# A change to a kernel

A Trainium2 kernel in raw Bass. Each change is traced through the code before it is run; then its result is given, and at the end why.

## The inputs

From the reference program:

~~~python
kernel_name = 'mk_adaln_d1_jaxref_r4_58890e'
_drawn_inputs = setup_inputs
def setup_inputs(seed: int=0):
    np.random.seed(seed)
    _w = jnp.asarray
    def _L0_attn_setup():
        import jax, jax.numpy as jnp
        import numpy as np
        B, T, EMB, HEADS = (4, 512, 256, 16)
        CHUNK = EMB // HEADS
        key = jax.random.key(seed)
        kx, kq, kk, kv, ku = jax.random.split(key, 5)
        s = CHUNK ** (-0.5)
        return {'x': jax.random.normal(kx, (B, T, EMB), jnp.float32), 'Wq': jax.random.normal(kq, (CHUNK, CHUNK), jnp.float32) * s, 'Wk': jax.random.normal(kk, (CHUNK, CHUNK), jnp.float32) * s, 'Wv': jax.random.normal(kv, (CHUNK, CHUNK), jnp.float32) * s, 'Wu': jax.random.normal(ku, (EMB, EMB), jnp.float32) * EMB ** (-0.5), 'bu': jnp.zeros((EMB,), jnp.float32)}
    _L0_attn_in = _L0_attn_setup()
    def _L0_ffn_setup():
        import jax, jax.numpy as jnp
        import numpy as np
        E = 16
        K = 4
        NG = 4
        TG = 2
        SCALE = 2.5
        NORM_TOPK = True
        H = 256
        I = 128
        SH_I = I * 2
        B, S = (2, 512)
        key = jax.random.key(seed)
        ks = jax.random.split(key, 9)
        def w(k, shape, fan_in):
            return jax.random.normal(k, shape, jnp.float32) * (1.0 / np.sqrt(fan_in))
        return {'hidden_states': jax.random.normal(ks[0], (B, S, H), jnp.float32), 'gate_w': w(ks[1], (E, H), H), 'gate_bias': jnp.zeros((E,), jnp.float32), 'Wg': w(ks[2], (E, I, H), H), 'Wu': w(ks[3], (E, I, H), H), 'Wd': w(ks[4], (E, H, I), I), 'Ws_g': w(ks[5], (SH_I, H), H), 'Ws_u': w(ks[6], (SH_I, H), H), 'Ws_d': w(ks[7], (H, SH_I), SH_I)}
    _L0_ffn_in = _L0_ffn_setup()
    _L0_c = _w((lambda *s: np.random.randn(*s).astype(np.float32) * 0.05)(1, 256))
    _L0_wmod = _w((lambda *s: np.random.randn(*s).astype(np.float32) * 0.05)(256, 6 * 256) * 256 ** (-0.5))
    _d = {'L0_attn_x': _L0_attn_in['x'], 'L0_attn_Wq': _L0_attn_in['Wq'], 'L0_attn_Wk': _L0_attn_in['Wk'], 'L0_attn_Wv': _L0_attn_in['Wv'], 'L0_attn_Wu': _L0_attn_in['Wu'], 'L0_attn_bu': _L0_attn_in['bu'], 'L0_ffn_gate_w': _L0_ffn_in['gate_w'], 'L0_ffn_gate_bias': _L0_ffn_in['gate_bias'], 'L0_ffn_Wg': _L0_ffn_in['Wg'], 'L0_ffn_Wu': _L0_ffn_in['Wu'], 'L0_ffn_Wd': _L0_ffn_in['Wd'], 'L0_ffn_Ws_g': _L0_ffn_in['Ws_g'], 'L0_ffn_Ws_u': _L0_ffn_in['Ws_u'], 'L0_ffn_Ws_d': _L0_ffn_in['Ws_d'], 'L0_c': _L0_c, 'L0_wmod': _L0_wmod}
    _x0 = _d['L0_attn_x']
    _d['L0_attn_x'] = jax.random.normal(jax.random.fold_in(jax.random.key(seed), 1), (1, 4096, 256), dtype=_x0.dtype)
    del _x0
    return _d
def setup_inputs(seed=0):
    import zlib
    import numpy as np
    out = dict(_drawn_inputs(seed))
    spreads = {'L0_attn_bu': (0.0, 0.1), 'L0_ffn_gate_bias': (0.0, 0.1)}
    factors = {}
    for name, (base, spread) in spreads.items():
        noise = np.random.default_rng([zlib.crc32(name.encode()), seed]).standard_normal(out[name].shape)
        drawn = base * np.exp(spread * noise) if base else spread * noise
        out[name] = jnp.asarray(drawn.astype(out[name].dtype))
    for name, factor in factors.items():
        out[name] = (out[name] * factor).astype(out[name].dtype)
    return out
~~~

## The kernel

This version passes the check below. Parts that the changes do not touch are left out, as marked.

~~~python
from contextlib import ExitStack
import concourse.bass as bass
from concourse import mybir
F32 = mybir.dt.float32
F32R = mybir.dt.float32r
BF16 = mybir.dt.bfloat16
I32 = mybir.dt.int32
ALU = mybir.AluOpType
ACT = mybir.ActivationFunctionType
AX_X = mybir.AxisListType.X
P = 128
T = 4096
# ... lines 13 to 17 left out
BW = 512
NB = T // BW
# ... lines 20 to 34 left out
I = 128
# ... lines 36 to 42 left out
def row_of_ones(eng, t, slot, g):
    row = RG * g + ROWS
    return eng.dma_start(t["K"][slot][row:row + 1, :, :].rearrange("a p (m n) -> a (p m) n", n=BW).bitcast(F32),
                         t["ones"][0:1, :].unsqueeze(1).broadcast_to([1, HG // 2 * NB, BW]))
def load_k(eng, t, d, G, c0, c1, which):
    for ab in range(2):
        for part in range(3):
            load_k_part(eng, t, d, G, ab, part, c0, c1, which)
def load_k_part(eng, t, d, G, ab, part, c0, c1, which):
    rows = d["ks"][part % 2, HG * C * G:HG * C * (G + 1), c0:c1]
    r0 = RG * ab + C * part
    eng.dma_start(t["K"][G % 2][r0:r0 + C, :, c0:c1].bitcast(F32),
                  rows.rearrange("(p g c) n -> g c p n", g=2, c=C)[ab]).then_inc(which, 16)
def load_q(eng, t, d, n):
    G, j = BLOCKS[n]
    for ab in range(2):
        for part in range(3):
            rows = d["qs"][part // 2, HG * C * G:HG * C * (G + 1), j * BW:(j + 1) * BW]
# ... lines 61 to 63 left out
def prepare(nc, t, d):
    with ExitStack() as ctx:
        def sb(name, shape, dt):
            return ctx.enter_context(nc.sbuf_tensor(name, shape, dt))
        def sem(name):
            return ctx.enter_context(nc.semaphore(name))
# ... lines 70 to 80 left out
        V = t["V"]
# ... lines 82 to 102 left out
        s_pool, s_const, s_dve = sem("pool_chain"), sem("constants"), sem("dve_chain")
# ... lines 104 to 111 left out
        with nc.Block() as block:
            @block.sync
            def _(sp):
# ... lines 115 to 153 left out
            def _(pool):
# ... lines 155 to 168 left out
                pool.memset(half[:, :], -0.5).then_inc(s_const, 1)
                pool.wait_ge(s_const, 1)
# ... lines 171 to 179 left out
                link(pool.memset(t["idh"][:, :, :], 0.0))
                select(t["idh"][:, 0, :], ALU.not_equal, 1.0, 0, [[-1, P]], 1)
                select(t["idh"][:, 1, :], ALU.not_equal, 1.0, RG, [[-1, P]], 1)
                select(t["idh"][:, 1, :], ALU.not_equal, 1.0, -RG, [[-1, P]], 1)
                power(2)
                link(pool.memset(t["maskh"][:, 0, :], 0.0))
                select(t["maskh"][:, 0, :], ALU.is_ge, MASKED, 0, [[-1, P]], 1)
# ... lines 187 to 190 left out
                link(pool.tensor_tensor(t["maskh"][:, 1, :], swap[:, 0, :], swap[:, 1, :], ALU.add))
                power(3)
            @block.vector
            def _(dve):
# ... lines 195 to 199 left out
                dve.wait_ge(s_const, 1)
# ... lines 201 to 273 left out
            def _(act):
# ... lines 275 to 286 left out
                    for i in range(2):
                        ins = act.activation(
                            V[:, :, 2 * e + i, :].rearrange("p g (a c) -> p g a c", c=VC)[:, :, :, 0:C],
                            vps[:, i * D:(i + 1) * D].rearrange("p (g a c) -> p g a c", g=NG4, c=C), ACT.Copy)
                    ins.then_inc(s_vc, 1)
                act.wait_ge(s_v1, 1)
                modulated(0)
                for c, (b, s, w) in enumerate(chunks):
                    if s == 0 and w == 0 and b + 1 < NB:
                        modulated(b + 1)
                    act.wait_ge(s_qk, c + 1)
                    if c >= PR:
                        act.wait_ge(s_store[c % PR], 16 * (c // PR))
                    act.activation(hl[:, c % PR, 0, :], qk[c % QKR][:, :], ACT.Copy).then_inc(s_hi, 1)
                    if s == 0:
                        values(c)
            @block.tensor
            def _(pe):
                def columns(j0, j1):
                    for j in range(j0, j1):
                        for s in range(NS):
                            ins = pe.matmul(modp[:, j:j + 1], wmod[:, s, j * P:(j + 1) * P], scol[:, s:s + 1],
                                            start=(s == 0), stop=(s == NS - 1))
                    return ins
                pe.wait_ge(s_silu, 1)
                pe.wait_ge(s_wm, 16)
                columns(0, 4).then_inc(s_modp, 1)
                pe.wait_ge(s_const, 1)
                pe.wait_ge(s_wbd, 1)
                def turn(b):
                    pe.wait_ge(s_xn, TPB * (b + 1))
                    for s in range(NS):
                        if b:
                            pe.wait_ge(s_hT, NS * (b - 1) + s + 1)
                        for i in range(TPB):
                            ins = pe.transpose(tp[s][:, i * P:(i + 1) * P],
                                               xn[:, b % 2, i, s * P:(s + 1) * P], t["identf"][:, :])
                        ins.then_inc(s_tp, 1)
                def values(e):
                    if e:
                        pe.wait_ge(s_vc, e)
                    for i in range(2):
                        n = 2 * e + i
                        for s in range(NS):
                            ins = pe.matmul(vps[:, i * D + s * P:i * D + (s + 1) * P],
                                            hT[:, n // TPB, s, n % TPB * P:(n % TPB + 1) * P],
                                            wbd[:, 2, :], start=True, stop=True)
                    ins.then_inc(s_vp, 1)
                def gate_columns():
                    pe.wait_ge(s_wm2, 16)
                    pe.wait_ge(s_mod, 1)
                    pe.wait_ge(s_wide, 1)
                    for s in range(NS):
                        pe.matmul(tp[1][:, :], scolb[:, s, :], wmod[:, s, 3 * D:5 * D], start=(s == 0),
                                  stop=(s == NS - 1))
                    for s in range(NS):
                        pe.matmul(tp[0][:, 0:D], scolb[:, s, :], wmod[:, s, 5 * D:6 * D], start=(s == 0),
                                  stop=(s == NS - 1))
                    for s in range(NS):
                        ins = pe.matmul(modp[0:1, 16:16 + D], scol[:, s:s + 1], wmod[:, s, 2 * D:3 * D],
                                        start=(s == 0), stop=(s == NS - 1))
                    ins.then_inc(s_modp, 1)
                turn(0)
                for c, (b, s, w) in enumerate(chunks):
                    if s == 0 and w == 0:
                        if b + 1 < NB:
                            turn(b + 1)
                        pe.wait_ge(s_hT, 2 * b + 2)
                    if s == 1 and b == 1 and w == 0:
                        gate_columns()
                    if c >= QKR:
                        pe.wait_ge(s_lo, c - QKR + 1)
                    pe.matmul(qk[c % QKR][:, :], wbd[:, w, :], hT[:, b, s, :],
                              start=True, stop=True).then_inc(s_qk, 1)
                    if s == 0:
                        values(c)
                pe.wait_ge(s_mod, 2)
                pe.matmul(modp[:, :], ones1[:, :], grow[:, :], start=True, stop=True).then_inc(s_bc, 1)
PAIRS = HG // 2
QR = 6
# ... lines 367 to 372 stand in the diff
        return wide + narrow
    return wide[:2] + [k for pair in zip(narrow, wide[2:]) for k in pair] + wide[2 + len(narrow):]
BLOCKS = [(G, j) for G in range(NG4) for j in (range(NB) if G % 2 == 0 else range(NB - 1, -1, -1))]
STEPS = [(G, j, k) for G, j in BLOCKS for k in key_order(j)]
FIRST = [i for i, step in enumerate(STEPS) if i == 0 or STEPS[i - 1][:2] != step[:2]]
LAST = [i - 1 for i in FIRST[1:]] + [len(STEPS) - 1]
NUMBER = {gj: n for n, gj in enumerate(BLOCKS)}
PIECES = ((0, BW), (BW, 4 * BW), (4 * BW, T))
def query_start(j, k):
    return max(0, k - TPB * j) * P
def halves(s):
    c0 = query_start(*STEPS[s][1:])
    return [(max(c0, h), h + BW // 2) for h in (0, BW // 2) if c0 < h + BW // 2]
PIECES_BEFORE = [sum(len(halves(i)) for i in range(s)) for s in range(len(STEPS) + 1)]
DIAGONALS_BEFORE = [sum(k >= TPB * j for G, j, k in STEPS[:s]) for s in range(len(STEPS) + 1)]
def attention_order():
    jobs = []
    for n, (G, j) in enumerate(BLOCKS):
        own = [(n, p, r, c, BW if c < j else (r + 1) * P) for r in range(TPB) for c in range(j + 1)
               for p in range(PAIRS)]
        jobs += [(x, i == 0, i == len(own) - 1) for i, x in enumerate(own)]
    upto = [sum(PAIRS * TPB * (j + 1) for G, j in BLOCKS[:n + 1]) for n in range(len(BLOCKS))]
    marks = [(FIRST[n] - 3.0, upto[n]) for n in range(len(BLOCKS)) if n <= NB or n >= 3 * NB]
    def target(now):
        for (s0, c0), (s1, c1) in zip(marks, marks[1:]):
            if now < s1:
                return c0 + (c1 - c0) * max(0.0, now - s0) / (s1 - s0)
        return marks[-1][1]
    pieces = [(s, h) for s in range(len(STEPS)) for h in range(len(halves(s)))]
    events, turned, closed = [], [], []
    ring, sent, asked, weighed = [0], [0], [0], [0]
    def ask(finished):
        while asked[0] < min(len(BLOCKS), finished + QR):
            events.append(("Q", asked[0]))
            asked[0] += 1
    def scores(now, most=len(jobs)):
        until = sent[0] + most
        while sent[0] < min(until, len(jobs)) and target(now) >= sent[0] + 1 - 1e-6:
            x, first, last = jobs[sent[0]]
            if x[0] >= asked[0]:
                return
            events.append(("S", (ring[0], x, first)))
            ring[0] += 1
            sent[0] += 1
            if last:
                events.append(("NM", x[0]))
                turned.append((now + 1.0, x[0]))
    def closing(now):
        before = len(events)
        while turned and turned[0][0] <= now:
            n = turned.pop(0)[1]
            events.extend([("MT", (ring[0], n)), ("M", n)])
            ring[0] += 1
        while closed and closed[0][0] <= now:
            events.append(("YO", (ring[0], closed.pop(0)[1])))
            ring[0] += 1
        return 1 if len(events) > before and now >= FIRST[NB] else len(jobs)
    def weigh(now, upto_piece):
        while weighed[0] < upto_piece:
            s, h = pieces[weighed[0]]
            events.append(("PV", (s, h)))
            weighed[0] += 1
            if s in LAST and h == len(halves(s)) - 1:
                events.append(("OD", LAST.index(s)))
                closed.append((now + 2.0, LAST.index(s)))
    cut_at = [s for n, (G, j) in enumerate(BLOCKS) for s in range(FIRST[n] + 9, FIRST[n] + TPB * (j + 1) - 2, 5)]
    cut_at = cut_at[:3 * U]
    assert len(cut_at) == 3 * U
    asked[0] = 3
    scores(0)
    closing(1.0)
    ask(0)
    for s, (G, j, k) in enumerate(STEPS):
        if 0 <= s - 16 < 6:
            events.append(("K", (1, s - 16, None)))
        for G2 in (2, 3):
            first = LAST[NUMBER[(G2 - 2, 7 if G2 == 2 else 0)]] + 4
            if 0 <= s - first < 6:
                events.append(("K", (G2, s - first, None)))
        if s % 4 == 1 and 0 <= s // 4 - 6 < FILLS:
# ... lines 453 to 474 left out
def attend(nc, t, d):
    with ExitStack() as ctx:
        def sb(name, shape, dt):
            return ctx.enter_context(nc.sbuf_tensor(name, shape, dt))
        def sem(name):
            return ctx.enter_context(nc.semaphore("at_" + name))
        t["K"].append(sb("K1", [P, PAIRS, T], F32R))
        K, Q = t["K"], t["Q"]
        V, idh, maskh = t["V"], t["idh"], t["maskh"]
# ... lines 484 to 492 left out
        S = [ctx.enter_context(nc.psum_tensor(f"S{i}", [P, 2, BW], F32)) for i in range(S_RING)]
# ... lines 494 to 496 left out
        s_k = [None] + [sem(f"k{G}_in") for G in range(1, NG4)]
        s_q = t["s_q"]
        s_m = [sem(f"m_in{i}") for i in range(2)]
        s_ones, s_zero = t["s_ones"], sem("o_zero")
        s_full, s_free, s_nm = sem("s_full"), sem("s_free"), sem("nm_full")
        s_st, s_exp, s_pv, s_od, s_y = sem("st_full"), sem("exp_done"), sem("pv_done"), sem("od_done"), sem("y_chain")
        s_tri = sem("triangle_cleared")
        s_pad, s_pads = sem("pad_made"), sem("pads_out")
        s_wl, s_wp, s_ws = sem("w_in"), sem("w_parts"), sem("w_out")
        events = attention_order()
        ring_of = {(kind, e[1]): e[0] for kind, e in events if kind in ("MT", "YO")}
        def needs(eng):
            reached = {}
            def need(name, which, value):
                if value > reached.get(name, 0):
                    reached[name] = value
                    eng.wait_ge(which, value)
            return need
        def units_before(n):
            return HG * (LAST[n] + 1)
        with nc.Block() as block:
            @block.sync
            def _(sp):
                need = needs(sp)
                for g in range(2):
                    row_of_ones(sp, t, 1, g).then_inc(s_ones[1], 16)
                for kind, e in events:
                    if kind == "K":
                        G, i, _ = e
                        if G > 1:
                            need("st", s_st, HG * (TPB * NB * (NB + 1) // 2) * (G - 1))
                        load_k_part(sp, t, d, G, i // 3, i % 3, 0, T, s_k[G])
                    elif kind == "Q":
                        if e >= QR:
                            need("st", s_st, units_before(e - QR))
                        load_q(sp, t, d, e)
                    elif kind == "M":
                        need("free", s_free, ring_of[("MT", e)] + 1)
                        for ab in range(2):
                            row = RG * ab + ROWS
                            sp.dma_start(
                                Q[row:row + 1, e % QR, :, :].rearrange("a p (r q) -> a (p r) q", q=P).bitcast(F32),
                                mrow[PAIRS * TPB * ab:PAIRS * TPB * (ab + 1), e % 2, :].bitcast(F32)
                            ).then_inc(s_m[e % 2], 16)
                    elif kind == "PF":
                        need("pad", s_pad, 2)
                        c0 = NG * (e % TPB)
                        sp.dma_start(d["lists"][e * P:(e + 1) * P, :], pad[:, c0:c0 + XW]).then_inc(s_pads, 16)
                    elif kind == "WL":
                        need("wp", s_wp, 3 * e)
                        sp.dma_start(wraw[:, :], d["wcat"][e // 3][:, e % 3 * D:e % 3 * D + D]).then_inc(s_wl, 16)
                    elif kind == "WS":
                        need("wp", s_wp, 3 * e + 3)
                        for i, name in enumerate(("whi", "wlo")):
                            sp.dma_start(d[name][e // 3][:, e % 3 * D:e % 3 * D + D], wcut[:, i, :].bitcast(F32)
                                         ).then_inc(s_ws, 16)
                need("ws", s_ws, 32 * 3 * U)
                need("pads", s_pads, 16 * FILLS)
            @block.gpsimd
            def _(pool):
                need = needs(pool)
                pool.memset(pad[:, 0:D + E], 0.0).then_inc(s_pad, 1)
                pool.iota(pad[:, D + E:D + E + TPB * NG], [[P, TPB], [0, NG]], base=2 * T, channel_multiplier=1,
                          allow_small_or_imprecise_dtypes=True).then_inc(s_pad, 1)
                for kind, e in events:
                    if kind == "WP":
                        need("wl", s_wl, 16 * (e + 1))
                        need("ws", s_ws, 32 * e)
                        if e % 3 == 2:
                            pool.tensor_tensor(wraw[:, :], wraw[:, :], t["gbB"][:, :], ALU.mult).then_inc(s_wp, 1)
                            need("wp", s_wp, 3 * e + 1)
                        pool.tensor_copy(wcut[:, 0, :], wraw[:, :]).then_inc(s_wp, 1 + (e % 3 < 2))
                        need("wp", s_wp, 3 * e + 2)
                        pool.tensor_tensor(wcut[:, 1, :], wraw[:, :], wcut[:, 0, :], ALU.subtract).then_inc(s_wp, 1)
                    elif kind == "ST" and e[1] == 1:
                        s = e[0]
                        G, j, k = STEPS[s]
                        if k >= TPB * j:
                            c0 = query_start(j, k)
                            need("exp", s_exp, HG * (s + 1))
                            tri = prob[:, s % NP, :, c0:c0 + P]
                            pool.affine_select(out=tri, in_=tri, compare_op=ALU.is_ge, fill=0.0, base=0,
                                               pattern=[[0, HG], [1, P]], channel_multiplier=-1).then_inc(s_tri, 1)
# ... lines 580 to 585 stand in the diff
                        G, j = BLOCKS[n]
                        if first:
                            need(f"q{n % QR}", s_q[n % QR], 16 * 6 * (n // QR + 1))
                            if G:
                                need(f"k{G}", s_k[G], 16 * 6)
                        if G == 0:
                            i = 0 if c == 0 else 1 if c < 4 else 2
                            need(f"piece{i}", s_piece[i], 16 * 6)
                        need("free", s_free, slot - S_RING + 1)
                        out = S[slot % S_RING]
                        diag = c == j
                        for ab in range(2):
                            g = slice(RG * ab, RG * ab + ROWS)
                            ins = pe.matmul(out[:, ab, 0:w], Q[g, n % QR, p, r * P:(r + 1) * P],
                                            K[G % 2][g, p, c * BW:c * BW + w], start=True, stop=not diag)
                        if diag:
                            for h in range(2):
                                for ab in range(2):
                                    g = slice(RG * ab, RG * (ab + 1))
# ... lines 605 to 610 stand in the diff
                        n = NUMBER[(G, j)]
                        if s in FIRST and p == 0:
                            need(f"m{n % 2}", s_m[n % 2], 16 * 2 * (n // 2 + 1))
                            need(f"ones{G % 2}", s_ones[G % 2], 16 * 2)
                        u = HG * s + 2 * p
                        need("exp", s_exp, u - ST_BANKS + 2)
                        c0 = query_start(j, k)
                        for ab in range(2):
                            g = slice(RG * ab, RG * ab + SROWS)
                            pe.matmul(ST[(u + ab) % ST_BANKS][:, c0:BW], K[G % 2][g, p, k * P:(k + 1) * P],
                                      Q[g, n % QR, p, c0:BW], start=True, stop=True).then_inc(s_st, 1)
                    elif kind == "PV":
                        s, h = e
                        G, j, k = STEPS[s]
                        if s in FIRST:
                            need("zero", s_zero, 1)
                            need("od", s_od, NUMBER[(G, j)])
                        if k >= TPB * j:
                            need("tri", s_tri, DIAGONALS_BEFORE[s + 1])
                        else:
                            need("exp", s_exp, HG * (s + 1))
                        c0, c1 = halves(s)[h]
                        for a in range(HG):
                            ins = pe.matmul(O[32 * a:32 * a + VC, c0:c1], V[:, G, k, VC * a:VC * (a + 1)],
                                            prob[:, s % NP, a, c0:c1], start=s in FIRST and h == 0,
                                            stop=s in LAST, tile_position=(0, 32 * a),
                                            skip_group_check=True)
                        ins.then_inc(s_pv, 1)
                    elif kind == "MT":
                        slot, n = e
                        need("nm", s_nm, n + 1)
# ... lines 642 to 647 stand in the diff
                        need("free", s_free, slot - S_RING + 1)
                        for i in range(TPB):
                            ins = pe.transpose(S[slot % S_RING][:, 0, i * P:(i + 1) * P],
                                               od[:, n % 2, i * P:(i + 1) * P], t["identf"][:, :])
                        ins.then_inc(s_full, 1)
            @block.scalar
            def _(act):
                need = needs(act)
                for kind, e in events:
                    if kind == "ST":
                        s, p = e
                        G, j, k = STEPS[s]
                        c0 = query_start(j, k)
                        if s >= NP:
                            need("pv", s_pv, PIECES_BEFORE[s - NP + 1])
                        for ab in range(2):
                            u = HG * s + 2 * p + ab
                            need("st", s_st, u + 1)
                            act.activation(prob[:, s % NP, 2 * p + ab, c0:BW], ST[u % ST_BANKS][:, c0:BW],
                                           ACT.Exp).then_inc(s_exp, 1)
                    elif kind == "OD":
                        need("pv", s_pv, PIECES_BEFORE[LAST[e] + 1])
                        if e >= 2:
                            need("full", s_full, ring_of[("YO", e - 2)] + 1)
                        act.activation(od[:, e % 2, :], O[:, :], ACT.Copy).then_inc(s_od, 1)
            @block.vector
            def _(dve):
                need = needs(dve)
                dve.memset(O[:, :], 0.0).then_inc(s_zero, 1)
                for kind, e in events:
                    if kind == "S":
                        slot, (n, p, r, c, w), first = e
                        need("full", s_full, slot + 1)
                        if first and n >= 2:
                            need("nm", s_nm, n - 1)
                        a, step = TPB * p + r, PAIRS * TPB
                        dve.tensor_reduce(mx[:, n % 2, a:a + step + 1:step, c], S[slot % S_RING][:, :, 0:w],
                                          AX_X, ALU.max).then_inc(s_free, 1)
                    elif kind == "NM":
                        need("free", s_free, slot + 1)
                        if e >= 2:
                            need("full", s_full, ring_of[("MT", e - 2)] + 1)
                        dve.tensor_reduce(nm[:, e % 2, :], mx[:, e % 2, :, 0:BLOCKS[e][1] + 1], AX_X, ALU.max,
                                          negate=True).then_inc(s_nm, 1)
                    elif kind == "MT":
                        slot_m, n = e
                        need("full", s_full, slot_m + 1)
                        if n >= 2:
                            need(f"m{n % 2}", s_m[n % 2], 16 * 2 * (n // 2))
                        dve.tensor_copy(mrow[:, n % 2, :], S[slot_m % S_RING][0:HG * TPB, 0, 0:P]
                                        ).then_inc(s_free, 1)
                    elif kind == "YO":
                        slot_y, n = e
                        G, j = BLOCKS[n]
                        need("full", s_full, slot_y + 1)
                        m = S[slot_y % S_RING][:, 0, :].rearrange("p (i a c) -> p i a c", i=TPB, c=32)
                        dve.reciprocal(rl[:, n % 2, :, :], m[:, :, :, C]).then_inc(s_y, 1)
                        need("y", s_y, n + 1)
                        dve.tensor_tensor(
                            t["y"][:, TPB * j:TPB * j + TPB, HG * C * G:HG * C * (G + 1)].rearrange(
                                "p i (a c) -> p i a c", c=C), m[:, :, :, 0:C],
                            rl[:, n % 2, :, :].unsqueeze(3).broadcast_to([P, TPB, HG, C]),
                            ALU.mult).then_inc(s_free, 1)
def project(nc, t, d, whole):
    with ExitStack() as ctx:
        def sb(name, shape, dt):
            return ctx.enter_context(nc.sbuf_tensor(name, shape, dt))
        def sem(name):
            return whole.enter_context(nc.semaphore(name))
        wu = sb("wu", [P, NS, D], F32)
        gwT = sb("gwT", [P, NS, E], F32)
        yT = sb("yT", [P, NS, BW], F32)
        h2 = sb("h2", [P, 2, NS, BW], F32)
        stats = sb("stats2", [P, 2, TPB, 6], F32)
        mv = sb("mv2", [P, 2, TPB, 2], F32)
        ve = sb("ve2", [P, 2, TPB], F32)
        rstd = sb("rstd2", [P, 2, TPB], F32)
        down = sb("minus_mean", [P, 2, TPB], F32)
        half = sb("half2", [P, TPB], F32)
        r = t["routing"]
# ... lines 728 to 730 left out
        gl = [ctx.enter_context(nc.psum_tensor(f"gl{i}", [P, BW], F32)) for i in range(2)]
# ... lines 732 to 738 left out
        s_gl, s_sig, s_mask, s_place = sem("gl"), sem("sigmoid"), sem("chosen"), sem("place")
# ... lines 740 to 742 left out
        s_const, s_xm, s_mul = sem("route_constants"), sem("x_normed"), sem("x_scaled")
        xe = t["xe"]
        STEPS = NB + 4
# ... lines 746 to 761 left out
        def scalar(act):
# ... lines 763 to 771 left out
            def sigmoid(g):
                act.wait_ge(s_gl, g + 1)
                act.activation(r["scores"][g], gl[g][:, 0:QT * E].rearrange("p (a n) -> p a n", n=E),
# ... lines 775 to 799 left out
        def gpsimd(pool):
# ... lines 801 to 812 left out
            link(pool.memset(r["every"], 1.0))
            link(pool.tensor_copy(r["earlier"], r["every"]))
            link(pool.affine_select(out=r["earlier"], in_=r["earlier"], compare_op=ALU.is_gt, fill=0.0,
# ... lines 816 to 823 left out
            pool.memset(r["carry"][:, 0, :], 0.0).then_inc(s_const, 1)
# ... lines 825 to 842 left out
        def vector(dve):
# ... lines 844 to 852 left out
            def route(steps):
                for _ in range(steps if routing["left"] else 0):
# ... lines 855 to 867 left out
                    dve.tensor_tensor(x, x, pj[i][:, :].rearrange("p (a n) -> p a n", a=2),
                                      ALU.add).then_inc(s_x1r, 1)
                    route(3)
                dve.wait_ge(s_x1r, 2 * b + 2)
                for i in range(TPB):
                    dve.bn_stats(stats[:, b % 2, i, :], x_of(b)[:, i, :]).then_inc(s_dve, 1)
                    n[0] += 1
                    route(2)
                dve.wait_ge(s_dve, n[0])
                for i in range(TPB):
                    ins = dve.bn_aggr(mv[:, b % 2, i, :], stats[:, b % 2, i, :])
                link(ins)
                dve.tensor_scalar(ve[:, b % 2, :], mv[:, b % 2, :, 1], EPS, None, ALU.add).then_inc(s_ve, 1)
            def modulated(b):
                rows = xe[:, TPB * b:TPB * b + TPB, 0:D]
                if b == 0:
                    dve.wait_ge(s_const, 1)
                dve.wait_ge(s_xm, TPB * (b + 1))
                dve.tensor_tensor(rows, rows, t["modB"][:, 1, :].unsqueeze(1).broadcast_to([P, TPB, D]),
                                  ALU.mult).then_inc(s_mul, 1)
                route(5)
                dve.wait_ge(s_mul, b + 1)
                dve.tensor_tensor(rows, rows, t["modB"][:, 0, :].unsqueeze(1).broadcast_to([P, TPB, D]),
                                  ALU.add).then_inc(s_xn, 1)
                route(5)
            def routed():
                dve.wait_ge(s_sig, 1)
                dve.wait_ge(s_bias, 16)
                yield from choose(dve, t, 0, s_mask)
                dve.wait_ge(s_place, 1)
                yield from place_rows(dve, t, 0, gl[0][:, QT * E:QT * (E + 2 * NG)])
            for k in range(STEPS):
                if 0 <= k - 1 < NB:
                    residual(k - 1)
                if 0 <= k - 2 < NB:
                    modulated(k - 2)
                if k == 7:
                    routing["left"] = routed()
            route(6 * NT)
            dve.nop().then_inc(s_rows, 1)
        def tensor(pe):
            def turn(b):
                for s in range(NS):
                    if b >= 1:
                        pe.wait_ge(s_yT, NS * (b - 1) + s + 1)
                    for i in range(TPB):
                        ins = pe.transpose(tpy[s][:, i * P:(i + 1) * P],
                                           t["y"][:, TPB * b + i, s * P:(s + 1) * P], t["identf"][:, :])
                    ins.then_inc(s_tpy, 1)
            def proj(b):
                pe.wait_ge(s_yT, NS * (b + 1))
                for i in range(TPB):
                    if b >= 1 and i % 2 == 0:
                        pe.wait_ge(s_x1r, 2 * (b - 1) + i // 2 + 1)
                    for s in range(NS):
                        ins = pe.matmul(pj[i // 2][:, (i % 2) * D:(i % 2 + 1) * D],
                                        yT[:, s, i * P:(i + 1) * P], wu[:, s, :],
                                        start=(s == 0), stop=(s == NS - 1))
                    if i % 2:
                        ins.then_inc(s_pj, 1)
            def normed(b):
                pe.wait_ge(s_xn, b + 1)
                for s in range(NS):
                    if b >= 1:
                        pe.wait_ge(s_h2, NS * (b - 1) + s + 1)
                    for i in range(TPB):
                        ins = pe.transpose(tpx[s][:, i * P:(i + 1) * P],
                                           xe[:, TPB * b + i, s * P:(s + 1) * P], t["identf"][:, :])
                    ins.then_inc(s_tpx, 1)
            def logits(b):
                pe.wait_ge(s_h2, NS * (b + 1))
                for i in range(TPB):
                    m = b % 4 * TPB + i
                    for s in range(NS):
                        ins = pe.matmul(gl[b // 4][:, m * E:(m + 1) * E],
                                        h2[:, b % 2, s, i * P:(i + 1) * P], gwT[:, s, :],
                                        start=(s == 0), stop=(s == NS - 1))
                if b % 4 == 3:
                    ins.then_inc(s_gl, 1)
            for k in range(STEPS):
# ... lines 948 to 956 stand in the diff
                    normed(k - 3)
                if 0 <= k - 4 < NB:
                    logits(k - 4)
                if k == 8:
                    pe.wait_ge(s_mask, 1)
                    count_places(pe, t, 0, gl[0][:, QT * E:QT * (E + 2 * NG)]).then_inc(s_place, 1)
    return sync, scalar, gpsimd, vector, tensor
QT = 4 * TPB
def routing_space(buf):
    sizes = (("sc0", QT * E), ("sc1", QT * E), ("sfc", QT * E), ("left", QT * E), ("earlier", P), ("every", P),
             ("first_row", QT * NG), ("chosen0", QT * NG), ("chosen1", QT * NG), ("gs", QT * NG), ("grank", QT * NG),
             ("gtmp", QT * NG), ("place", QT * NG), ("top", QT * 8), ("wsum", QT), ("both", QT), ("later", QT),
             ("carry", 3 * NG), ("bias", E), ("steps8", NB), ("upto4", NG * NG), ("tile_no", NTILES),
             ("tile_16", NTILES), ("ntile", NG), ("cum", NG), ("skip", NTILES), ("row_f", NTILES))
    r, at = {}, 0
    for name, n in sizes:
        r[name] = buf[:, at:at + n]
        at += n
    assert at <= EPG * BW
    for name in ("sc0", "sc1", "sfc", "left"):
        r[name] = r[name].rearrange("p (t e) -> p t e", e=E)
    for name in ("first_row", "chosen0", "chosen1", "gs", "grank", "gtmp", "place", "upto4", "carry"):
        r[name] = r[name].rearrange("p (t e) -> p t e", e=NG)
    r["top"] = r["top"].rearrange("p (t k) -> p t k", k=8)
    r["scores"], r["chosen"] = [r["sc0"], r["sc1"]], [r["chosen0"], r["chosen1"]]
    flat = r["sfc"].rearrange("p t e -> p (t e)")
    r["past"] = flat[:, 0:NTILES * NG].rearrange("p (t e) -> p t e", e=NG)
    r["over"] = flat[:, NTILES * NG:NTILES * NG + NG * NB].rearrange("p (e n) -> p e n", n=NB)
    r["all_g"] = flat[:, NTILES * NG + NG * NB:NTILES * NG + NG * NB + NTILES]
    return r
def choose(dve, t, g, s_mask):
    r = t["routing"]
    score, mask, grank, gtmp, gs = r["scores"][g], r["chosen"][g], r["grank"], r["gtmp"], r["gs"]
    sfc, left, top, wsum = r["sfc"], r["left"], r["top"], r["wsum"]
    for i in range(NG):
        ins = dve.memset(grank[:, :, i:i + 1], float(NG - 1 - i))
    yield ins
    yield dve.tensor_tensor(sfc, score, r["bias"].unsqueeze(1).broadcast_to([P, QT, E]), ALU.add)
    g4 = sfc.rearrange("p t (g k) -> p t g k", k=E // NG)
    twos = sfc.rearrange("p t (m k) -> p t m k", k=2)
    big, small = left[:, :, 0:2 * NG], left[:, :, 2 * NG:4 * NG]
    dve.tensor_tensor(big, twos[:, :, :, 0], twos[:, :, :, 1], ALU.max)
    yield dve.tensor_tensor(small, twos[:, :, :, 0], twos[:, :, :, 1], ALU.min)
    big, small = (v.rearrange("p t (g k) -> p t g k", k=2) for v in (big, small))
    dve.tensor_tensor(gs, big[:, :, :, 0], big[:, :, :, 1], ALU.max)
    dve.tensor_tensor(gtmp, big[:, :, :, 0], big[:, :, :, 1], ALU.min)
    yield dve.tensor_tensor(top[:, :, 0:NG], small[:, :, :, 0], small[:, :, :, 1], ALU.max)
    yield dve.tensor_tensor(gtmp, gtmp, top[:, :, 0:NG], ALU.max)
    yield dve.tensor_tensor(gs, gs, gtmp, ALU.add)
    for k in range(1, NG):
        m = NG - k
        yield dve.tensor_tensor(gtmp[:, :, 0:m], gs[:, :, 0:m], gs[:, :, k:NG], ALU.is_ge)
        yield dve.tensor_tensor(grank[:, :, k:NG], grank[:, :, k:NG], gtmp[:, :, 0:m], ALU.add)
        yield dve.tensor_tensor(grank[:, :, 0:m], grank[:, :, 0:m], gtmp[:, :, 0:m], ALU.subtract)
    dve.tensor_scalar(mask, grank, float(TG) - 0.5, None, ALU.is_lt).then_inc(s_mask, 1)
    dve.wait_ge(s_mask, 1)
    yield dve.tensor_tensor(g4, g4, mask.unsqueeze(3).broadcast_to([P, QT, NG, E // NG]), ALU.mult)
    yield dve.tensor_scalar(gtmp, mask, -1.0, -MASKED, ALU.add, ALU.mult)
    yield dve.tensor_tensor(g4, g4, gtmp.unsqueeze(3).broadcast_to([P, QT, NG, E // NG]), ALU.add)
    for i in range(QT):
        ins = dve.max(top[:, i, :], sfc[:, i, :])
    yield ins
    yield dve.memset(top[:, :, TOPK:8], MASKED)
    for i in range(QT):
        ins = dve.match_replace(left[:, i, :], top[:, i, :], sfc[:, i, :], MASKED)
    yield ins
    yield dve.tensor_tensor(left, sfc, left, ALU.is_gt)
    yield dve.tensor_tensor(score, score, left, ALU.mult)
    yield dve.tensor_reduce(wsum, score, AX_X, ALU.add)
    yield dve.tensor_scalar(wsum, wsum, 1e-20, None, ALU.add)
    yield dve.reciprocal(wsum, wsum)
    yield dve.tensor_scalar(wsum, wsum, RSCALE, None, ALU.mult)
    xe = t["xe"][:, g * QT:(g + 1) * QT, :]
    dve.tensor_tensor(xe[:, :, D:D + E], score, wsum.unsqueeze(2).broadcast_to([P, QT, E]), ALU.mult)
    slots = xe[:, :, D + E:XW]
    yield dve.tensor_copy(slots[:, :, 0], t["token2"][:, g * QT:(g + 1) * QT])
    for k in range(1, NG):
        yield dve.tensor_tensor(slots[:, :, k], slots[:, :, k - 1], mask[:, :, k - 1], ALU.add)
def count_places(pe, t, g, out):
    r = t["routing"]
    mask = r["chosen"][g].rearrange("p t e -> p (t e)")
    pe.matmul(out[:, 0:QT * NG], r["earlier"], mask, start=True, stop=True)
    return pe.matmul(out[:, QT * NG:2 * QT * NG], r["every"], mask, start=False, stop=True, skip_group_check=True)
def place_rows(dve, t, g, counted):
    r = t["routing"]
    place, both, later = r["place"], r["both"], r["later"]
# ... lines 1043 to 1096 left out
def experts(nc, t, d, project_sync, project_scalar, project_gpsimd, project_vector, project_tensor):
    jobs = [("S", b) for b in range(FIRST_S)] + [("R", r) for r in range(NTILES)] \
        + [("S", b) for b in range(FIRST_S, NB)]
    job_of = {job: q for q, job in enumerate(jobs)}
    items, ends = [], []
    for q, (kind, x) in enumerate(jobs):
        n = 2 if kind == "S" else EPG
# ... lines 1104 to 1107 left out
    weighed_at = {("R", q + 1): 1 if jobs[q][0] == "S" else 2 for q in range(len(jobs) - 1) if jobs[q + 1][0] == "R"}
# ... lines 1109 to 1120 left out
    with ExitStack() as ctx:
        def sb(name, shape, dt):
            return ctx.enter_context(nc.sbuf_tensor(name, shape, dt))
        def sem(name):
            return ctx.enter_context(nc.semaphore("ex_" + name))
# ... lines 1126 to 1144 left out
        slot = sb("slot", [P, 2, TPB], F32)
# ... lines 1146 to 1169 left out
        with nc.Block() as block:
            @block.sync
            def _(sp):
# ... lines 1173 to 1232 left out
            def _(pool):
# ... lines 1234 to 1281 left out
            def _(pe):
                project_tensor(pe)
                need = needs(pe)
                def turn(q):
# ... lines 1286 to 1289 left out
                    for half in range(NS):
                        for i in range(TPB):
                            rows = xe[:, TPB * x + i, :] if kind == "S" else xs[:, i, :]
# ... lines 1293 to 1362 left out
            def _(act):
# ... lines 1364 to 1401 left out
            def _(dve):
# ... lines 1403 to 1412 left out
                def slots(r):
                    need("xs", s_xs, 16 * (r + 1))
                    need("slot", s_slot, r)
# ... lines 1416 to 1421 left out
                    dve.tensor_reduce(slot[:, r % 2, :], pick[:, :, :], AX_X, ALU.add).then_inc(s_slot, 1)
                    need("slot", s_slot, r + 1)
                    if r >= 4:
                        need("sc", s_sc, 16 * TPB * (r - 3))
                    dve.tensor_copy(idt[:, r % 4, :], slot[:, r % 2, :]).then_inc(s_idt, 1)
                def begin(b):
                    rows = xe[:, TPB * b:TPB * b + TPB, 0:D]
                    need("tp", s_tp, written[("T", job_of[("S", b)])])
# ... lines 1430 to 1435 left out
                def take(q):
                    kind, x = jobs[q]
                    need("tp", s_tp, written[("B", q)])
                    if kind == "S":
# ... lines 1440 to 1445 left out
                def combine(h):
                    rows = xe[:, 2 * h:2 * h + 2, 0:D]
                    need("tpf", s_tpf, use_of[("B", job_of[("S", h // 2)])] + 1)
# ... lines 1449 to 1470 left out
                for it, (q, k, last) in enumerate(items):
                    kind, x = jobs[q]
                    if kind == "S" and k == 0:
# ... lines 1474 to 1499 left out
def build(nc, d):
    with ExitStack() as ctx:
        def sb(c, name, shape, dt):
            return c.enter_context(nc.sbuf_tensor(name, shape, dt))
# ... lines 1504 to 1513 left out
        with ExitStack() as mid:
            t["gab"] = sb(mid, "gab", [P, 2 * D], F32)
            t["modB"] = sb(mid, "modB", [P, 2, D], F32)
            with ExitStack() as early:
                t["idh"] = sb(early, "idh", [P, 2, P], BF16)
                t["maskh"] = sb(early, "maskh", [P, 2, P], BF16)
# ... lines 1520 to 1532 left out
            for name, shape, dt in (("token2", [P, NT], F32), ("rows", [P, NT, TG], I32), ("group4", [P, NG], F32),
                                    ("tile_g", [P, NTILES], F32), ("tile_unit", [P, NTILES], I32),
                                    ("tile_row", [P, NTILES], I32), ("tile_cw", [P, NTILES], I32)):
                t[name] = ctx.enter_context(nc.sbuf_tensor(name, shape, dt, side="right"))
# ... lines 1537 to 1541 left out
def kernel(**inputs):
# ... lines 1543 to 1547 left out
        both = _np.concatenate([w, s.reshape(2, I, D)], axis=0)
# ... lines 1549 to 1559 left out
    d = {k[3:]: nc.dram_tensor(k, v.shape, mybir.dt.from_np(v.dtype), kind="ExternalInput").ap()
# ... lines 1561 to 1574 left out
~~~

## The check

Each version is built for the chip and then run in the instruction-level simulator with its race detector on. The run must end, and the outputs must be finite and agree with the reference within bounds. A version can fail by a data race, a semaphore race, a deadlock, NaN or inf, wrong values, a read of memory that it has not written, or a refusal by the build. The simulator fills memory that was never written with NaN and refuses most reads of bytes that still belong to an earlier tile.

## Change 1, to the kernel above

~~~diff
--- before.py
+++ after.py
@@ -367,6 +367,7 @@
 NP = 4
 ST_BANKS = 3
 S_RING = 2
+BUSY = 12
 def key_order(j):
     wide, narrow = list(range(TPB * j + 1)), list(range(TPB * j + 1, TPB * (j + 1)))
     if j == 0:
@@ -580,6 +581,10 @@
             @block.tensor
             def _(pe):
                 need = needs(pe)
+                spare = maskh[:, :, :].rearrange("p h n -> p (h n)")
+                def keep_busy(out, times):
+                    for _ in range(times):
+                        pe.matmul(out, idh[:, 0, :], spare[:, 0:out.shape[-1]], start=True, stop=True)
                 for kind, e in events:
                     if kind == "S":
                         slot, (n, p, r, c, w), first = e
@@ -605,6 +610,8 @@
                                     ins = pe.matmul(out[:, ab, r * P:(r + 1) * P], idh[g, h, :], maskh[g, h, :],
                                                     start=False, stop=h == 1)
                         ins.then_inc(s_full, 1)
+                        if G == 0 and w < BW:
+                            keep_busy(out[:, 0, w:min(BW, w + 2 * P)], 1)
                     elif kind == "ST":
                         s, p = e
                         G, j, k = STEPS[s]
@@ -642,6 +649,8 @@
                         need("free", s_free, slot - S_RING + 1)
                         pe.transpose(S[slot % S_RING][0:HG * TPB, 0, 0:P], nm[:, n % 2, :],
                                      t["identf"][:, :]).then_inc(s_full, 1)
+                        if n < NB:
+                            keep_busy(S[slot % S_RING][:, 1, 0:2 * P], BUSY)
                     elif kind == "YO":
                         slot, n = e
                         need("od", s_od, n + 1)
@@ -948,9 +957,11 @@
                 if k < NB:
                     turn(k)
                 if k == 1:
+                    pe.wait_ge(s_const, 1)
+                    for _ in range(BUSY):
+                        pe.matmul(gl[1][:, 0:P], r["every"], r["earlier"], start=True, stop=True)
                     pe.wait_ge(s_wus, NS)
                     pe.wait_ge(s_gw, 16)
-                    pe.wait_ge(s_const, 1)
                 if 0 <= k - 1 < NB:
                     proj(k - 1)
                 if 0 <= k - 3 < NB:
~~~

### Trace

1. The diff, hunk by hunk.
 - `BUSY = 12` is a new module constant.
 - In `attend`, PE gains `spare`, a [P, 256] bf16 view of `maskh`, and `keep_busy`, which issues matmuls with `idh[:, 0, :]` as stationary operand and `start=True, stop=True`.
 - In "S", after `ins.then_inc(s_full, 1)`, one filler goes to `out[:, 0, w:min(BW, w + 2 * P)]` when `G == 0 and w < BW`.
 - In "MT", after its `s_full` increment, 12 fillers go to `S[slot % S_RING][:, 1, 0:2 * P]` when `n < NB`.
 - In `project`, at k == 1, the `s_const` wait moves up and 12 fp32 matmuls write `gl[1][:, 0:P]` from `r["every"]` and `r["earlier"]`.

2. Operands of `keep_busy`. `idh` and `maskh` are [P, 2, P] BF16, both filled over all partitions by pool in `prepare`, and already read by PE in the diagonal matmuls. Output widths are 256, 256 and 128 fp32 columns, inside one bank, K = 128, M = 128. The rearrange joins two adjacent dims. bf16 with bf16 into fp32 PSUM is legal, and the values are finite.

3. Bank layout. `S` entries are `[P, 2, BW] F32`, 4 KiB per partition, so each ab half is 512 fp32, which is one 2 KiB bank. The "S" filler targets ab = 0, the same bank as the scores just produced. The "MT" filler targets ab = 1, the other bank.

4. "S" filler, first trip. n = 0, G = 0, j = 0, and the first job is p = 0, r = 0, c = 0, w = 128, slot 0. PE writes columns 0:128 of both halves, adds the diagonal mask, and the last matmul raises `s_full` to 1. Then the filler writes `out[:, 0, 128:384]`. DVE executes `need("full", s_full, slot + 1)`, satisfied at 1, and starts `tensor_reduce` over `S[0][:, :, 0:128]`. Is anything ordering that read against the filler? The filler carries no increment, and DVE waits only on the matmul before it. PE's next `need("free", s_free, slot - S_RING + 1)` concerns later slots: slot 2 waits for `s_free` 1. So the filler and the read are unordered.

5. Does disjointness save it? The columns are 128:384 against 0:128, so no byte is shared. But the Trainium skill's PSUM page says a TensorE write and a VectorE read of one bank in the same 32-partition quadrant at once raise `PSUM_COLLISION`, even at disjoint columns, and that guarding must be by bank and quadrant. Both accesses cover all 128 partitions, hence all four quadrants of S[0]'s first bank. The pair is a bank conflict that nothing orders.

6. Other trips. r = 1 gives w = 256 and filler 256:512; r = 2 gives 384:512; r = 3 gives w = 512 and no filler. On block j = 7 the same holds at c = 7, where `diag` is true. Off the diagonal w = BW. So the pattern repeats for three values of r, two pairs p and eight blocks: 48 fillers, each behind an increment DVE is waiting for.

7. Does `start=True` damage the scores? It clears bits in the bank, not data, and the group is finished. The next user of the ring entry starts its own group. Values stay right if timing is kind.

8. "MT" filler. DVE reads `S[slot_m % S_RING][0:HG * TPB, 0, 0:P]`, first bank only; the fillers sit in the second. The earlier reader of that second bank was slot - 2, covered by `need("free", s_free, slot - S_RING + 1)`. The next reader waits for an `s_full` raised by a later PE matmul, and matmuls complete in program order. This one closes.

9. `project` filler. Pool writes `every` and `earlier` through linked operations before `pool.memset(r["carry"][:, 0, :], 0.0).then_inc(s_const, 1)`, and PE waits for `s_const` first. `gl[1]` is first written by `logits(4)` at k = 8 and read by ACT after `s_gl` 2, both later. Could the moved wait hang? The same count was awaited a line or two later with only `s_wus` and `s_gw` between; part of pool's and ACT's code is left out, but no printed line makes the constants depend on PE passing those waits.

10. Weighing. Steps 8 and 9 show no fault. Step 4 is met in the first attention job: the PE filler and the DVE reduction share bank and quadrants with no ordering, on every schedule. The expected report is a PSUM conflict on S0 between the tensor and vector engines.

Verdict before the run: it fails with a data race (chance of passing: 7 in 100).

### Result

The version failed with a data race.

~~~text
PsumBankConflict: PSUM bank conflict (core 0): DVE READ(S0) and the earlier PE WRITE(S0) both use PSUM bank 0, partitions 0-31, and nothing orders them: the earlier instruction is PE instruction #182 and engine DVE is only synchronized with PE instructions through #181.
Prior Instruction I-2187 :  PE Matmult out=[dt.float32@S0_set+128:[[1024, 128], [1, 256]]] in=[dt.bfloat16@maskh_set:[[256, 128], [1, 256]], dt.bfloat16@idh_set:[[256, 128], [1, 128]]] start_tensor_calc=True stop_tensor_calc=True tile_size=(128, 128) tile_position=(0, 0) 
Current Instruction I-20284 : DVE TensorReduce wait:S[at_s_full]>=1 out=[dt.float32@mx_set:[[256, 128], [64, 2]]] in=[dt.float32@S0_set:[[1024, 128], [512, 2], [1, 128]]] op=AluOpType.max axis=AxisListType.X  update:S[at_s_free]++1
  Fi
~~~

## Trying a fix

Step 4 found this fault. PE #182 is its filler, 256 columns at `S0_set+128`; #181 is the matmul carrying `s_full`, for which the DVE `TensorReduce` waits at `at_s_full>=1`. The message is cut after `Fi`. The filler must precede the whole score group.

~~~diff
--- before.py
+++ after.py
@@ -600,4 +600,6 @@
                         out = S[slot % S_RING]
                         diag = c == j
+                        if G == 0 and w < BW:
+                            keep_busy(out[:, 0, w:min(BW, w + 2 * P)], 1)
                         for ab in range(2):
                             g = slice(RG * ab, RG * ab + ROWS)
@@ -611,6 +613,4 @@
                                                     start=False, stop=h == 1)
                         ins.then_inc(s_full, 1)
-                        if G == 0 and w < BW:
-                            keep_busy(out[:, 0, w:min(BW, w + 2 * P)], 1)
                     elif kind == "ST":
                         s, p = e
~~~

The filler now follows the `s_free` wait, which covers the slot's previous reader, and precedes the matmul that raises `s_full`, which covers the next. The scores' `start=True` comes after the filler's, so the diagonal matmuls still accumulate on set bits. Semaphore counts stay the same. The `MT` fillers use the other bank. The remaining risk is the early `gl[1]` filler, whose order after Pool's constants and possible bank sharing rest partly on left-out lines. Chance of passing: 90 in 100.

The patched version passed the check.

The run confirms that the filler's new place, between the `s_free` wait and `s_full`, passes; the patched version was not run on a chip. The patch cures the fault and keeps all 48 fillers. It gives up their overlap with the reduction that `s_full` releases. "The filler must precede the whole score group" is too strong: after the last diagonal matmul, with `s_full` raised by the filler, would also be ordered.

## Why change 1 failed

The deciding rule, in the Trainium skill's PSUM page, goes by bank and 32-partition quadrant. Before the change the increment sat on PE's last write of the slot, and `s_free` held back the next use.

A chip would be exposed too: that page says overlapping accesses end with status 1004 and give colliding readers mostly wrong data. Whether the two overlap in time on a given trip was not measured.

The trace in hindsight. The forecast of a data race was right. Step 4 decided it by asking what orders the read against a filler placed after the increment; step 5 supplied the bank and quadrant rule despite disjoint columns.

Steps 8 and 9 closed the "MT" and `gl[1]` fillers. The patched version keeps both and passes, which agrees in the simulator only. Step 9 rested partly on left-out lines, namely the rest of pool's and ACT's code, and said so for the hang.

To carry over. When a PE instruction is added after the matmul that signals a PSUM slot as full, check whether it writes a bank and quadrant that the woken engine reads or writes, even at other columns. If it does, something must order the two. The "MT" filler, in the other bank of its slot, was accepted.
